# A change to a kernel

A Trainium2 kernel in raw Bass. Each change is traced through the code before it is run; then its result is given, and at the end why.

## The inputs

From the reference program:

~~~python
kernel_name = 'mk_seq_preln_d1_jaxref_r4_9b5737'
~~~

The reference program's inputs, by name, type and shape:

~~~text
L0_attn_x: float32 [8, 1024, 256]
L0_attn_mem: float32 [64, 256]
L0_attn_wq: float32 [256, 256]
L0_attn_wk: float32 [256, 256]
L0_attn_wv: float32 [256, 256]
L0_attn_wo: float32 [256, 256]
L0_attn_w1: float32 [1024, 256]
L0_attn_b1: float32 [1024]
L0_attn_w2: float32 [256, 1024]
L0_attn_b2: float32 [256]
L0_attn_lin1: float32 [256, 256]
L0_attn_lin2: float32 [256, 256]
L0_attn_alpha: float32 []
L0_attn_theta: float32 []
L0_ffn_gate_w: float32 [8, 256]
L0_ffn_gate_b: float32 [8]
L0_ffn_W1: float32 [8, 256, 1024]
L0_ffn_b1: float32 [8, 1024]
L0_ffn_W2: float32 [8, 1024, 256]
L0_ffn_b2: float32 [8, 256]
~~~

## The kernel

This version passes the check below. Parts that the changes do not touch are left out, as marked.

~~~python
import numpy as np
import concourse.bass as bass
from concourse import mybir
from concourse.alu_op_type import AluOpType as ALU
from contextlib import ExitStack
F32 = mybir.dt.float32
F32R = mybir.dt.float32r
BF16 = mybir.dt.bfloat16
I32 = mybir.dt.int32
U16 = mybir.dt.uint16
ACTF = mybir.ActivationFunctionType
AX = mybir.AxisListType
P = 128
B, S, D = 8, 1024, 256
HID = 1024
# ... lines 16 to 18 left out
NBLK = NT // P
GRP = 4
NGRP = NBLK // GRP
NPAIR = NBLK // 2
KC = D // P
HC = HID // P
E, TOPK = 8, 2
ROUTED = 4 * 512
CAP = -(-5 * ROUTED * TOPK // (4 * E))
NSLOT = E * CAP
SLOTS = TOPK * NSLOT
ROW = D + 4
CLEAR = 5
# ... lines 32 to 35 left out
NCH = len(SIZES)
NZ = 3
OUTSIDE = 65536.0
SB = CAP // P
# ... lines 40 to 59 left out
    def at(self, *key):
        n = self.count.get(key if len(key) > 1 else key[0], 0)
        return self.sem, self.base + n * self.step if n else 0
# ... lines 63 to 69 left out
    def wait_ge(self, sem, value):
        if value > self.seen.get(sem.num, 0):
            self.engine.wait_ge(sem, value)
            self.seen[sem.num] = value
# ... lines 74 to 92 left out
MEM_BLOCK = -1
# ... lines 94 to 154 left out
def attention_phase(nc, io, sems, shared, next_xT, next_b1, oT_out):
    with ExitStack() as ctx:
        made = []
        def sb(name, shape, dt=F32):
            return ctx.enter_context(nc.sbuf_tensor(name, shape, dt))
        def ps(name, shape, dt=F32):
            return ctx.enter_context(nc.psum_tensor(name, shape, dt))
        def signal(name, events, step=1):
            made.append(Signal(sems, name, events, step))
            return made[-1]
# ... lines 165 to 168 left out
        ident, masks = sb("a_ident", [P, P]), sb("a_masks", [P, 3, 2 * P])
# ... lines 170 to 173 left out
        mv = [sb(f"ln_mv{i}", [P, GRP, 2]) for i in range(2)]
        rstd = [sb(f"ln_rstd{i}", [P, 2, GRP]) for i in range(2)]
# ... lines 176 to 197 left out
        x_v = io["x"].rearrange("(g j p) d -> g p j d", j=GRP, p=P)
# ... lines 199 to 203 left out
        groups, turns = range(NGRP), range(MEM_BLOCK, NBLK)
# ... lines 205 to 219 left out
        xT_high = signal("xT_high", kinds["x"])
# ... lines 221 to 228 left out
        xT_low, prob_made = signal("xT_low", kinds["x"]), signal("prob_made", turns)
# ... lines 230 to 256 left out
        def tensor(e):
            pe = Engine(e)
            def transpose_x(G, h):
                s, n = slot(G), min(2, blocks(G))
                ps_x = bank("x", G, h)[:].rearrange("p (k t) -> p k t", k=KC)
# ... lines 262 to 349 left out
        def scalar(e):
            act = Engine(e)
            def copy_x(G, h):
                n = min(2, blocks(G))
                cols = slice(2 * h * P, (2 * h + n) * P)
                ps_x = bank("x", G, h)[:].rearrange("p (k t) -> p k t", k=KC)
# ... lines 356 to 436 left out
        def vector(e):
            dve = Engine(e)
            def norm_stats(G, part):
                s, src = G % 2, x_g[G % 2]
# ... lines 441 to 455 left out
            def norm_apply(G, part):
                s, src = G % 2, x_g[G % 2]
# ... lines 458 to 472 left out
            def round_x(G, h):
# ... lines 474 to 477 left out
                ps_x = bank("x", G, h)[:].rearrange("p (k t) -> p k t", k=KC)
# ... lines 479 to 600 left out
        def sync(e):
# ... lines 602 to 639 left out
            for a in TURNS:
# ... lines 641 to 658 left out
                if a == NBLK - GRP:
# ... lines 660 to 664 left out
                    sp.wait_ge(*xT_low.at(NGRP - 2, 1))
                    e.dma_start(shared.pair_xT(0), io["xT_d"][0]).then_inc(*next_xT(0))
                    sp.wait_ge(*xT_out[1].at(NGRP - 1, 1))
                    sp.wait_ge(*xT_low.at(NGRP - 1, 1))
                    e.dma_start(shared.xT[1][:], io["b1"]).then_inc(*next_b1(0))
# ... lines 670 to 673 left out
            block.gpsimd(gpsimd)
            block.sync(sync)
        sems.give_back(made)
class Routed:
    def __init__(self, sb, sems):
        self.rows = [sb(f"xn2_{i}", [P, GRP, ROW]) for i in range(3)]
        self.slot = [sb(f"scatter_rows{i}", [P, TOPK, GRP], I32) for i in range(2)]
        self.ident = sb("r_ident", [P, P])
        self.w2 = sb("r_w2_h", [P, HC, D], F32R), sb("r_w2_l", [P, HC, D], F32R)
        self.out = [[Signal(sems, f"rows_out{k}{i}", [(C, j) for C in range(i, NCH, 3) for j in range(SIZES[C])], 16, new=True)
                     for i in range(3)] for k in range(TOPK)]
    def landed(self, k, C):
        return self.out[k][C % 3].at(C, SIZES[C] - 1) if C >= 0 else (self.out[k][0].sem, 0)
    def scatter(self, e, io, k, C):
        for j in range(SIZES[C]):
            e.indirect_dma_start(
                io["xbuf_d"][k], bass.IndirectOffsetOnAxis(ap=self.slot[C % 2][:, k, j:j + 1], axis=0), self.rows[C % 3][:, j], None,
                bounds_check=NSLOT - 1, oob_is_err=False).then_inc(*self.out[k][C % 3](C, j))
# ... lines 692 to 698 left out
def gradient_banks():
    z = [("z", g, i) for g in range(TILES) for i in range(2)]
    out = [("hT", g, i) for g in range(2) for i in range(2)] + [("pred", 0), ("dT", 0)]
    for p in range(1, PAIRS):
# ... lines 703 to 710 left out
        g1 = [("g1", p - 1, t) for t in range(4)]
# ... lines 712 to 721 left out
def parts_of(C):
    return [slice(0, 2), slice(2, 4)] if C == NCH - 1 else [slice(0, GRP)]
def final_part(C):
    return C, len(parts_of(C)) - 1
# ... lines 726 to 731 left out
def gradient_phase(nc, io, sems, shared, halves, g1, g2, b1n, b2n, first_xT, b1_in, oT_out, chunk_in):
    with ExitStack() as ctx:
        made = []
        def sb(name, shape, dt=F32):
            return ctx.enter_context(nc.sbuf_tensor(name, shape, dt))
        def ps(name, shape, dt=F32):
            return ctx.enter_context(nc.psum_tensor(name, shape, dt))
        def signal(name, events, step=1):
            made.append(Signal(sems, name, events, step))
            return made[-1]
        hf = [sb(f"h_full{i}", [P, HID]) for i in range(2)]
        rest = [sb("silu_rest", [P, HID]), shared.oT]
        sp = shared.x + [sb(f"silu_slope{i}", [P, HID]) for i in (2, 3)]
# ... lines 745 to 750 left out
        ident, row_scale, b2c = sb("g_ident", [P, P]), sb("mem_row_scale", [P, P]), sb("b2_col", [P, KC])
        b1 = shared.xT[1]
# ... lines 753 to 777 left out
        cols = [slice(0, 512), slice(512, 1024)]
# ... lines 779 to 784 left out
        rows_out = signal("rows_out", range(SLOTS // P // CLEAR), 16)
# ... lines 786 to 801 left out
        xT_low, xn_low = signal("g_xT_low", pairs), signal("g_xn_low", pairs)
# ... lines 803 to 810 left out
        xT_high, xn_high = signal("g_xT_high", pairs), signal("g_xn_high", pairs)
# ... lines 812 to 953 left out
        def scalar(e):
# ... lines 955 to 1003 left out
            def round_hT(p, b):
                g = 2 * p + b
                for half in range(2):
                    src = bank("hT", g, half)[:].rearrange("p (k t) -> p k t", k=4)
# ... lines 1008 to 1015 left out
            def round_dp(p):
                n = blocks_of(p)
                src = bank("dT", p)[:, 0:n * D].rearrange("p (b d) -> p b d", b=n)
# ... lines 1019 to 1103 left out
        def vector(e):
# ... lines 1105 to 1132 left out
            def rest_hT(p, b):
                g = 2 * p + b
                for half in range(2):
                    ks = slice(4 * half, 4 * half + 4)
                    src = bank("hT", g, half)[:].rearrange("p (k t) -> p k t", k=4)
# ... lines 1138 to 1165 left out
            def rest_dp(p):
                n = blocks_of(p)
                src = bank("dT", p)[:, 0:n * D].rearrange("p (b d) -> p b d", b=n)
# ... lines 1169 to 1188 left out
                e.tensor_tensor(dst, bank("g1", p, t)[:], dst, ALU.add).then_inc(*g1_added(p, t))
# ... lines 1190 to 1204 left out
                e.scalar_tensor_tensor(dst, bank("g1", NPAIR, t)[:], rates[:, 3:4], dst, ALU.mult, ALU.add).then_inc(*g1_added(NPAIR, t))
# ... lines 1206 to 1356 left out
        def sync(e):
# ... lines 1358 to 1366 left out
            def move_words(g):
# ... lines 1368 to 1370 left out
                e.dma_start(wordsT[b][:], hT_f[b][:].bitcast(U16), transpose=True).then_inc(*words_moved[b](g))
# ... lines 1372 to 1376 left out
            e.dma_start(ident[:], io["ident"]).then_inc(*ident_in(0))
# ... lines 1378 to 1381 left out
                e.dma_start(sp[2 + k][:], w2_v[:, k]).then_inc(*w2_in[k](0))
            for p in range(2):
                load_xn(p)
                load_oT(p)
            xbuf_rows = [x.rearrange("(p a) d -> p (a d)", p=P) for x in io["xbuf_d"]]
            width, parts_n = CLEAR * ROW, NSLOT // P // CLEAR
            sp_.wait_ge(*zeroed.at("g1"))
            sp_.wait_ge(*oT_in[1].at(1))
            for n in range(SLOTS // P // CLEAR):
                e.dma_start(xbuf_rows[n // parts_n][:, n % parts_n * width:(n % parts_n + 1) * width],
                            g1[:].rearrange("p a b -> p (a b)")[:, 0:width]).then_inc(*rows_out(n))
            e.dma_start(rates[:, 0:2], io["rates"]).then_inc(*rates_in(0))
            e.dma_start(b1c[:], io["b1c"]).then_inc(*b1c_in(0))
            load_xT(2)
            load_xn(2)
            for p in range(1, NPAIR):
# ... lines 1398 to 1412 left out
            sp_.wait_ge(*xT_low.at(NPAIR))
# ... lines 1414 to 1427 left out
    for C in range(NCH):
# ... lines 1429 to 1431 left out
def merge_phase(nc, io, sems, shared, routed, halves, g1, g2, b1n, b2n, chunk_in, first_w1, first_w2):
    with ExitStack() as ctx:
        made = []
        def sb(name, shape, dt=F32):
            return ctx.enter_context(nc.sbuf_tensor(name, shape, dt))
        def ps(name, shape, dt=F32):
            return ctx.enter_context(nc.psum_tensor(name, shape, dt))
        def signal(name, events, step=1, new=False):
            made.append(Signal(sems, name, events, step, new))
            return made[-1]
# ... lines 1442 to 1446 left out
        ident, before_f = routed.ident, sb("m_before_f", [P, P])
        earlier, ones = sb("m_before", [P, P], BF16), sb("m_ones", [P, P], BF16)
        experts = sb("expert_ids", [P, E])
        neg_half = sb("m_neg_half", [P, GRP])
        counts = sb("expert_counts", [P, TOPK, E])
# ... lines 1452 to 1458 left out
        hh, hl = sb("m_hh", [P, HC, T], F32R), sb("m_hl", [P, HC, T], F32R)
        om = sb("memT", [P, KC, T])
# ... lines 1461 to 1467 stand in the diff
        mx, sm = sb("router_max", [P, GRP]), sb("router_sum", [P, 2, GRP])
        top = sb("router_top", [P, GRP, 8])
        idx = sb("router_idx", [P, GRP, 8], mybir.dt.uint32)
        idf = sb("router_idf", [P, TOPK, GRP])
        hot = sb("router_hot", [P, TOPK, GRP, E], BF16)
        pos_e, pos = sb("router_pos_e", [P, TOPK, GRP, E]), sb("router_pos", [P, TOPK, GRP])
        keep = sb("router_keep", [P, TOPK, GRP])
        slots, slots2 = sb("router_slot", [P, TOPK, GRP]), sb("router_slot2", [P, TOPK, GRP])
        sidx = routed.slot
        tokens = sb("token_numbers", [P, NBLK])
        ps_z = [ps(f"m_ps_z{i}", [P, T]) for i in range(NZ)]
        ps_o = [ps(f"m_ps_o{i}", [P, T]) for i in range(2)]
        ps_r = ps("m_ps_r", [P, GRP, D])
        ps_s = ps("m_ps_s", [P, 512])
        ps_l, ps_c = ps_s[:, 0:GRP * E], ps_s[:, GRP * E:]
        x_v = io["x"].rearrange("(b p) d -> p b d", p=P)
# ... lines 1484 to 1491 left out
        tails = [(C, n) for C in chunks for n in range(len(parts_of(C)))]
# ... lines 1493 to 1499 left out
        merged_T, x2T_done, logits_done = (signal(n, tails) for n in ("merged_T", "x2T_done", "logits_done"))
        counts_done = signal("counts_done", chunks)
        h_made, h_low_last = signal("m_h_made", hidden_of), signal("m_h_low_last", chunks)
        xT_low, oT_low = signal("m_xT_low", chunks[1:]), signal("m_oT_low", chunks)
# ... lines 1504 to 1506 left out
        term2, merged, x1_made = (signal(f"m_{n}", tails) for n in ("term2", "merged", "x1_made"))
        stat_made, aggr_made, var_made, x2_made, numbered = (
            signal(f"m_{n}", tails) for n in ("stat", "aggr", "var", "x2", "numbered"))
# ... lines 1510 to 1514 left out
        xT_high, oT_high = signal("m_xT_high", chunks[1:]), signal("m_oT_high", chunks)
        lin_high, w2_high = signal("lin_high", range(2)), signal("m_w2_high", range(2))
        gate1_made, gate2_made = signal("gate1_made", kinds["gate1"]), signal("gate2_made", kinds["gate2"])
# ... lines 1518 to 1523 stand in the diff
        def bank(*u):
            return ps_o[turn[u] % 2]
# ... lines 1526 to 1531 left out
        def earlier_hidden(C, t, n):
            i = HC * C + t - n
            return hidden_of[i] if i >= 0 else (-1, 0)
        def low_made(C, t):
            return h_low_last.at(C) if t == HC - 1 else h_low.at(C, t)
        def tensor(e):
            pe = Engine(e)
            def hidden(C, t):
                mc, N = slice(t * P, (t + 1) * P), SIZES[C] * P
                pe.wait_ge(*xT_low.at(C))
# ... lines 1542 to 1583 left out
            def residual(C, n):
                blocks = parts_of(C)[n]
                pe.wait_ge(*merged.at(C, n))
                pe.wait_ge(*ident_in.at(0))
                pe.wait_ge(*x2T_full.at(*final_part(C - 1)))
                for j in range(blocks.start, blocks.stop):
                    for m in range(KC):
# ... lines 1591 to 1602 stand in the diff
                pe.wait_ge(*x2T_full.at(C, n))
                pe.wait_ge(*gate_in.at(0))
                pe.wait_ge(*placed.at(C - 1, 1))
                for j in range(blocks.start, blocks.stop):
                    for k in range(KC):
                        i = e.matmul(ps_l[:, j * E:(j + 1) * E], x2T[:, k, j * P:(j + 1) * P], gate[:, k], start=k == 0, stop=k == KC - 1)
# ... lines 1609 to 1620 left out
            for C in chunks:
                tail, sent = C >= 1, C >= 2
# ... lines 1623 to 1653 left out
        def scalar(e):
# ... lines 1655 to 1685 left out
            def round_xT(C):
                act.wait_ge(*chunk_in[C % 2].at(C, final_pair(C)))
                act.wait_ge(*z_done.at(C - 1, HC - 1))
                e.activation(xTh[:, :, 0:SIZES[C] * P], xT_f[C % 2][:, :, 0:SIZES[C] * P], ACTF.Copy).then_inc(*xT_high(C))
            def round_oT(C):
                act.wait_ge(*oT_in[C % 2].at(C, final_pair(C)))
                act.wait_ge(*gate1_done.at(C - 1, 1))
                e.activation(oTh[:, :, 0:SIZES[C] * P], oT[C % 2][:, :, 0:SIZES[C] * P], ACTF.Copy).then_inc(*oT_high(C))
            def round_lin(n):
                act.wait_ge(*lin_in[n].at(0))
                e.activation(lin[n][0][:], lin_f[n][:], ACTF.Copy).then_inc(*lin_high(n))
            def round_w2(k):
                r = slice(4 * k, 4 * k + 4)
                e.activation(w2h[:, r], g2[:, r], ACTF.Copy).then_inc(*w2_high(k))
            def copy_x2T(C, n):
                blocks = parts_of(C)[n]
                dst = x2T[:].rearrange("p m (j t) -> p m j t", t=P)[:, :, blocks]
                src = ps_r[:].rearrange("p j (m t) -> p m j t", m=KC)[:, :, blocks]
# ... lines 1704 to 1709 stand in the diff
                e.activation(pr[:, 0:SIZES[C]], lg[:, 0:SIZES[C]], ACTF.Exp).then_inc(*exp_made(C))
            for C in chunks:
                tail = C >= 1
# ... lines 1713 to 1715 left out
                if tail:
# ... lines 1717 to 1741 left out
                memory_out(C, 0)
                if C + 1 < NCH:
# ... lines 1744 to 1749 stand in the diff
            for n in range(2):
                gate2_part(NCH - 1, n)
            for k in range(KC):
                act.wait_ge(*first_w1.at(0))
                act.wait_ge(*z_done.at(NCH - 1, HC - 1))
# ... lines 1755 to 1760 stand in the diff
                act.wait_ge(*first_w2.at(0))
                act.wait_ge(*om_done.at(NCH - 1, 1))
                e.activation(w2h[:, r], g2[:, r], ACTF.Copy).then_inc(*e_w2_high(k))
        def vector(e):
            dve = Engine(e)
            def hidden(C, t):
                r = (HC * C + t) % NZ
# ... lines 1768 to 1770 left out
                e.scalar_tensor_tensor(hf[r][:, 0:N], ps_z[r][:, 0:N], b1n[:, t:t + 1], sig[r][:, 0:N], ALU.add, ALU.mult).then_inc(*h_made(C, t))
            def rest_hidden(C, t):
                dve.wait_ge(*h_high.at(C, t))
                N = SIZES[C] * P
                e.tensor_tensor(hl[:, t, 0:N], hf[(HC * C + t) % NZ][:, 0:N], hh[:, t, 0:N], ALU.subtract).then_inc(*h_low_last(C))
            def first_term(C):
                dve.wait_ge(*gate1_made.at(C, 1))
                e.tensor_tensor(ga[:], ga[:], oT[C % 2][:], ALU.mult).then_inc(*term1(C))
# ... lines 1779 to 1805 left out
            def residual(C, n):
# ... lines 1807 to 1810 left out
                dve.wait_ge(*x2_made.at(*final_part(C - 2)))
                e.tensor_tensor(x1[s][:, blocks], ps_r[:, blocks], x_t[s][:, blocks], ALU.add).then_inc(*x1_made(C, n))
            def norm_stats(C, n):
# ... lines 1814 to 1816 left out
                dve.wait_ge(*aggr_made.at(*final_part(C - 1)))
# ... lines 1818 to 1821 left out
                dve.wait_ge(*x2_made.at(*final_part(C - 1)))
                for j in js:
                    i = e.bn_aggr(mv[:, j], stats[:, j])
                i.then_inc(*aggr_made(C, n))
                dve.wait_ge(*aggr_made.at(C, n))
# ... lines 1827 to 1839 stand in the diff
            def router(C):
                n, wide = SIZES[C], [P, SIZES[C], E]
                src = ps_l.rearrange("p (j x) -> p j x", x=E)
                dve.wait_ge(*logits_done.at(*final_part(C)))
                dve.wait_ge(*gate_b_in.at(0))
                dve.wait_ge(*lg_shifted.at(C - 1))
                e.tensor_tensor(lg[:, 0:n], src[:, 0:n], gate_b[:].unsqueeze(1).broadcast_to(wide), ALU.add).then_inc(*lg_made(C))
# ... lines 1847 to 1850 left out
                e.tensor_tensor(lg[:, 0:n], lg[:, 0:n], mx[:, 0:n].unsqueeze(2).broadcast_to(wide), ALU.subtract).then_inc(*lg_shifted(C))
            def choose(C):
                n, wide = SIZES[C], [P, SIZES[C], E]
                dve.wait_ge(*exp_made.at(C))
                e.tensor_reduce(sm[:, 0, 0:n], pr[:, 0:n], AX.X, ALU.add).then_inc(*chosen(C, 0))
# ... lines 1856 to 1858 left out
                e.tensor_tensor(pr[:, 0:n], pr[:, 0:n], sm[:, 1, 0:n].unsqueeze(2).broadcast_to(wide), ALU.mult).then_inc(*chosen(C, 2))
# ... lines 1860 to 1879 left out
            def dispatch(C):
# ... lines 1881 to 1884 left out
                for k in range(TOPK):
                    src = ps_c[:, 0:n * n_hot].rearrange("p (j k x) -> p j k x", k=TOPK, x=E)[:, :, k]
# ... lines 1887 to 1889 left out
                e.tensor_tensor(counts[:], counts[:], ps_c[:, n * n_hot:(n + 1) * n_hot].rearrange("p (k x) -> p k x", x=E),
                                ALU.add).then_inc(*placed(C, 1))
                e.tensor_tensor(pos_e[:, :, 0:n], pos_e[:, :, 0:n], hot[:, :, 0:n], ALU.mult).then_inc(*placed(C, 2))
                dve.wait_ge(*placed.at(C, 2))
                e.tensor_reduce(pos[:, :, 0:n], pos_e[:, :, 0:n], AX.X, ALU.add).then_inc(*placed(C, 3))
                dve.wait_ge(*placed.at(C, 3))
                e.tensor_scalar(keep[:, :, 0:n], pos[:, :, 0:n], float(CAP), None, ALU.is_lt).then_inc(*placed(C, 4))
                e.scalar_tensor_tensor(slots[:, :, 0:n], idf[:, :, 0:n], float(CAP), pos[:, :, 0:n], ALU.mult, ALU.add).then_inc(*placed(C, 5))
                dve.wait_ge(*placed.at(C, 4))
                e.tensor_scalar(slots2[:, :, 0:n], keep[:, :, 0:n], -OUTSIDE, OUTSIDE, ALU.mult, ALU.add).then_inc(*placed(C, 6))
                dve.wait_ge(*placed.at(C, 6))
                for k in range(TOPK):
# ... lines 1902 to 1908 stand in the diff
                if tail:
                    first_term(C - 1)
                hidden(C, 0)
                hidden(C, 1)
                if tail:
                    second_term(C - 1, 0)
                hidden(C, 2)
                if tail:
# ... lines 1917 to 1972 left out
            for k in range(2):
                r = slice(4 * k, 4 * k + 4)
                dve.wait_ge(*e_w2_high.at(k))
                e.tensor_tensor(w2l[:, r], g2[:, r], w2h[:, r], ALU.subtract)
        def gpsimd(e):
            pool = Engine(e)
            def rest_hidden(C, t):
                pool.wait_ge(*h_high.at(C, t))
                N = SIZES[C] * P
                e.tensor_tensor(hl[:, t, 0:N], hf[(HC * C + t) % NZ][:, 0:N], hh[:, t, 0:N], ALU.subtract).then_inc(*h_low(C, t))
            def root(C, n):
                blocks = parts_of(C)[n]
                pool.wait_ge(*var_made.at(C, n))
                pool.wait_ge(*const_set.at(1))
                e.tensor_tensor(rstd[:, 1, blocks], rstd[:, 0, blocks], neg_half[:, blocks], ALU.pow).then_inc(*rstd_made(C, n))
# ... lines 1988 to 1998 stand in the diff
                for t in range(HC - 1):
                    rest_hidden(C, t)
                if C >= 1:
                    root(C - 1, 0)
                if C >= 2:
                    for k in range(TOPK):
# ... lines 2005 to 2009 left out
        def sync(e):
            sp = Engine(e)
            def load_oT(C):
                sp.wait_ge(*merged.at(*final_part(C - 2)))
                for h, pair in chunk_pairs(C):
                    e.dma_start(oT[C % 2][:, :, 2 * h * P:(2 * h + 2) * P], io["oT_d"][pair]).then_inc(*oT_in[C % 2](C, h))
            def load_x(C):
                sp.wait_ge(*x1_made.at(*final_part(C - 2)))
                e.dma_start(x_t[C % 2][:, 0:SIZES[C]], x_v[:, chunk_blocks(C)]).then_inc(*x_in[C % 2](C))
# ... lines 2019 to 2031 left out
            for C in chunks:
# ... lines 2033 to 2042 left out
                if C + 2 < NCH:
                    sp.wait_ge(*xT_low.at(C))
# ... lines 2045 to 2055 left out
ROUNDS = TOPK * E
def expert_phase(nc, io, sems, shared, routed, s1, s2, w1_in, w2_in):
    with ExitStack() as ctx:
        made = []
        def sb(name, shape, dt=F32):
            return ctx.enter_context(nc.sbuf_tensor(name, shape, dt))
        def ps(name, shape, dt=F32):
            return ctx.enter_context(nc.psum_tensor(name, shape, dt))
# ... lines 2064 to 2074 stand in the diff
        ys = sb("e_ys", [P, SB, D])
        rows = sb("token_rows", [P, SB, D])
        empty = sb("slot_empty", [P, SB])
# ... lines 2078 to 2084 stand in the diff
        groups = [others if i else first for i in range(ROUNDS)]
        rounds = range(ROUNDS)
        ups = [(i, t) for i in rounds for t in range(HC)]
        halves_of = [(i, k) for i in rounds for k in range(2)]
# ... lines 2089 to 2133 stand in the diff
                pe.wait_ge(*w1_low.at(i, KC - 1))
                pe.wait_ge(*h_full.at(*before(i, t, 2)))
                for s in range(2):
                    cols = slice(s * HALF, (s + 1) * HALF)
                    x = matmul_split(e, out[:, s, 0:HALF], [(w1h[:, k, mc], w1l[:, k, mc]) for k in range(KC)],
                                     [(xh[:, k, cols], xl[:, k, cols]) for k in range(KC)])
                x.then_inc(*up_done(i, t))
            def down(i, b, half):
                rows_b, ks, out = slice(b * P, (b + 1) * P), range(4 * half, 4 * half + 4), turn(i, b)
                if half == 0:
                    n = SB * i + b - 2
                    pe.wait_ge(*y_made.at(n // SB, n % SB))
                pe.wait_ge(*h_low.at(i, ks[-1]))
                pe.wait_ge(*w2_low.at(i, half))
                x = matmul_split(e, out, [(hh[:, k, rows_b], hl[:, k, rows_b]) for k in ks],
# ... lines 2149 to 2168 stand in the diff
            act = Engine(e)
            def round_w1(i):
                for k in range(KC):
                    act.wait_ge(*w1_in.at(i))
                    act.wait_ge(*up_done.at(i - 1, HC - 1))
                    e.activation(w1h[:, k], s1[:, k], ACTF.Copy).then_inc(*w1_high(i, k))
            def round_w2(i, k):
                r = slice(4 * k, 4 * k + 4)
                act.wait_ge(*w2_in.at(i))
# ... lines 2178 to 2187 stand in the diff
                act.wait_ge(*h_low.at(*before(i, t, NHF)))
                e.activation(hf[(HC * i + t) % NHF][:].rearrange("p (s n) -> p s n", s=2), ps_z[t % 2][:, :, 0:HALF],
                             ACTF.Relu, bias=b1[:, i % E, t:t + 1]).then_inc(*h_full(i, t))
            for n in range(len(groups[0])):
                round_slots(0, n)
            for i in rounds:
                for t in range(HC):
# ... lines 2195 to 2197 left out
                if i + 1 < ROUNDS:
# ... lines 2199 to 2201 left out
        def vector(e):
            dve = Engine(e)
            def rest_w1(i):
                for k in range(KC):
                    dve.wait_ge(*w1_high.at(i, k))
                    e.tensor_tensor(w1l[:, k], s1[:, k], w1h[:, k], ALU.subtract).then_inc(*w1_low(i, k))
            def rest_w2(i, k):
                r = slice(4 * k, 4 * k + 4)
# ... lines 2210 to 2232 stand in the diff
                dve.wait_ge(*y_done.at(i - 1, SB - 1))
                e.tensor_copy(hh[:, t], h[:]).then_inc(*h_high(i, t))
                dve.wait_ge(*h_high.at(i, t))
                e.tensor_tensor(hl[:, t], h[:], hh[:, t], ALU.subtract).then_inc(*h_low(i, t))
            def add_bias(i, b):
                dve.wait_ge(*rows_in.at(i, SB - 1))
                dve.wait_ge(*prob_made.at(i))
                dve.wait_ge(*b2_in.at(0))
                e.scalar_tensor_tensor(rows[:, b], b2[:, i % E], prob[i % 2][:, b:b + 1], rows[:, b],
                                       ALU.mult, ALU.add).then_inc(*rows_made(i, b))
            def weigh(i, b):
                dve.wait_ge(*y_done.at(i, b))
                dve.wait_ge(*rows_made.at(i, b))
                dve.wait_ge(*rows_out.at(i - 1, SB - 1))
                e.scalar_tensor_tensor(ys[:, b], turn(i, b), prob[i % 2][:, b:b + 1], rows[:, b], ALU.mult, ALU.add).then_inc(*y_made(i, b))
# ... lines 2248 to 2272 left out
        def gpsimd(e):
            pool = Engine(e)
            def gather(i):
                pool.wait_ge(*token_made.at(i))
                pool.wait_ge(*cleared.at(0))
                pool.wait_ge(*y_made.at(i - 1, SB - 1))
                pool.wait_ge(*rows_out.at(i - 1, SB - 1))
# ... lines 2280 to 2283 left out
            def scatter(i):
                for b in range(SB):
                    pool.wait_ge(*y_made.at(i, b))
                    e.indirect_dma_start(
                        io["out"], bass.IndirectOffsetOnAxis(ap=token[i % 2][:, b:b + 1], axis=0), ys[:, b], None,
                        bounds_check=NT - 1, oob_is_err=False).then_inc(*rows_out(i, b))
            for C in range(NCH - 2, NCH):
                routed.scatter(e, io, 1, C)
            e.memset(rows[:], 0.0).then_inc(*cleared(0))
            for i in rounds:
                gather(i)
                scatter(i)
        def sync(e):
# ... lines 2297 to 2311 stand in the diff
            def load_w2(i):
                sp.wait_ge(*w2_low.at(i - 1, 1))
                e.dma_start(s2[:], io["W2"][i % E].rearrange("(c p) n -> p c n", p=P)).then_inc(*w2_in(i))
            load_slots(0)
            e.dma_start(b1[:], io["eb1"]).then_inc(*b1_in(0))
# ... lines 2317 to 2320 left out
            for i in rounds:
                if i and i + 1 < ROUNDS:
                    load_w2(i + 1)
                if i + 2 < ROUNDS:
                    load_w1(i + 2)
                    load_slots(i + 2)
            sp.wait_ge(*rows_out.at(ROUNDS - 1, SB - 1))
# ... lines 2328 to 2333 left out
        sems.give_back(made)
def build(nc, io):
    io["xn_d"] = nc.dram_tensor("xn_d", [NPAIR + 1, P, 2, D], F32).ap()
    io["xT_d"] = nc.dram_tensor("xT_d", [NPAIR + 1, P, KC, 2 * P], F32).ap()
    io["oT_d"] = nc.dram_tensor("oT_d", [NPAIR + 1, P, KC, 2 * P], F32).ap()
    io["xbuf_d"] = [nc.dram_tensor(f"xbuf_d{k}", [NSLOT, ROW], F32).ap() for k in range(TOPK)]
    with ExitStack() as ctx:
        def sb(name, shape, dt=F32):
            return ctx.enter_context(nc.sbuf_tensor(name, shape, dt))
        sems = Semaphores(nc, ctx)
        shared = Shared(sb)
        next_xT, next_b1 = Signal(sems, "next_xT", [0], 16), Signal(sems, "next_b1", [0], 16)
        chunk_in = [Signal(sems, f"chunk_in{i}", [(C, h) for C in range(i, NCH, 2) for h, _ in chunk_pairs(C)], 16) for i in range(2)]
        w1_in, w2_in = Signal(sems, "e_w1_in", range(TOPK * E), 16), Signal(sems, "e_w2_in", range(TOPK * E), 16)
        oT_out = Signal(sems, "oT_out", [(G, h) for G in (MEM, *range(NGRP)) for h in range((blocks(G) + 1) // 2)], 16)
        attention_phase(nc, io, sems, shared, next_xT, next_b1, oT_out)
        g1, g2 = sb("new_w1T", [P, KC, HID]), sb("new_w2T", [P, HC, D])
        b1n, b2n = sb("new_b1", [P, HC]), sb("new_b2", [P, KC])
        halves = [sb(f"halves_{k}", [P, HC * 2 * P], F32R) for k in ("h", "l")]
        gradient_phase(nc, io, sems, shared, halves, g1, g2, b1n, b2n, next_xT, next_b1, oT_out, chunk_in)
        routed = Routed(sb, sems)
        merge_phase(nc, io, sems, shared, routed, halves, g1, g2, b1n, b2n, chunk_in, w1_in, w2_in)
        expert_phase(nc, io, sems, shared, routed, g1, g2, w1_in, w2_in)
# ... lines 2357 to 2367 left out
    io = {"x": a["L0_attn_x"].reshape(NT, D), "memp": np.zeros((P, D), np.float32)}
# ... lines 2369 to 2394 left out
    io = {k: nc.dram_tensor("in_" + k, v.shape, F32, kind="ExternalInput").ap() for k, v in arrays.items()}
# ... lines 2396 to 2399 left out
~~~

## The check

Each version is built for the chip and then run in the instruction-level simulator with its race detector on. The run must end, and the outputs must be finite and agree with the reference within bounds. A version can fail by a data race, a semaphore race, a deadlock, NaN or inf, wrong values, a read of memory that it has not written, or a refusal by the build. The simulator fills memory that was never written with NaN and refuses most reads of bytes that still belong to an earlier tile.

## Change 1, to the kernel above

~~~diff
--- before.py
+++ after.py
@@ -1461,7 +1461,8 @@
         omh, oml = (t[:, 2 * KC * D:2 * KC * D + KC * T].rearrange("p (k t) -> p k t", k=KC) for t in shared.keys)
         ga, gb = sb("gate1", [P, KC, T]), sb("gate2", [P, KC, T])
         x1 = [sb("x1_0", [P, GRP, D]), shared.oT[:].rearrange("p (j d) -> p j d", j=GRP)]
-        x2 = routed.rows
+        rows = routed.rows
+        x2 = sb("xn2_full", [P, GRP, D])
         x2T = sb("xn2T", [P, KC, T])
         stats, mv, rstd = sb("m_stats", [P, GRP, 6]), sb("m_mv", [P, GRP, 2]), sb("m_rstd", [P, 2, GRP])
         lg, pr = sb("logits", [P, GRP, E]), sb("router_probs", [P, GRP, E])
@@ -1518,6 +1519,7 @@
         om_high = signal("m_om_high", kinds["om"])
         e_w1_high, e_w2_high = signal("m_e_w1_high", range(KC)), signal("m_e_w2_high", range(2))
         x2T_full, exp_made = signal("x2T_full", tails), signal("m_exp_made", chunks)
+        x2_split = signal("m_x2_split", tails)
         const_set = signal("m_const_set", range(4))
         h_low = signal("m_h_low", [(C, t) for C, t in hidden_of if t < HC - 1])
         rstd_made = signal("m_rstd_made", tails)
@@ -1591,12 +1593,12 @@
                         i = e.transpose(ps_r[:, j, m * P:(m + 1) * P], ga[:, m, j * P:(j + 1) * P], ident[:])
                 i.then_inc(*merged_T(C, n))
             def transpose_x2(C, n):
-                z, blocks = x2[C % 3], parts_of(C)[n]
+                blocks = parts_of(C)[n]
                 pe.wait_ge(*x2_made.at(C, n))
                 pe.wait_ge(*x1_made.at(C, n))
                 for j in range(blocks.start, blocks.stop):
                     for m in range(KC):
-                        i = e.transpose(ps_r[:, j, m * P:(m + 1) * P], z[:, j, m * P:(m + 1) * P], ident[:])
+                        i = e.transpose(ps_r[:, j, m * P:(m + 1) * P], x2[:, j, m * P:(m + 1) * P], ident[:])
                 i.then_inc(*x2T_done(C, n))
             def router(C, n):
                 blocks = parts_of(C)[n]
@@ -1704,6 +1706,13 @@
                 act.wait_ge(*x2T_done.at(C, n))
                 act.wait_ge(*logits_done.at(*final_part(C - 1)))
                 e.activation(dst, src, ACTF.Copy).then_inc(*x2T_full(C, n))
+            def split_x2(C, n):
+                blocks = parts_of(C)[n]
+                act.wait_ge(*x2_made.at(C, n))
+                for k in range(TOPK):
+                    act.wait_ge(*routed.landed(k, C - 3))
+                e.activation(rows[C % 3][:, blocks, 0:D].bitcast(U16).rearrange("p j (s n) -> p j s n", s=2),
+                             x2[:, blocks].bitcast(U16).rearrange("p j (n s) -> p j s n", s=2), ACTF.Copy).then_inc(*x2_split(C, n))
             def exponent(C):
                 act.wait_ge(*lg_shifted.at(C))
                 act.wait_ge(*chosen.at(C - 1, 4))
@@ -1744,6 +1753,7 @@
                     round_oT(C + 1)
                 if tail:
                     copy_x2T(C - 1, 0)
+                    split_x2(C - 1, 0)
                 memory_out(C, 1)
                 if tail:
                     exponent(C - 1)
@@ -1755,6 +1765,8 @@
                 e.activation(w1h[:, k], g1[:, k], ACTF.Copy).then_inc(*e_w1_high(k))
             for n in range(2):
                 copy_x2T(NCH - 1, n)
+            for n in range(2):
+                split_x2(NCH - 1, n)
             exponent(NCH - 1)
             for k in range(2):
                 r = slice(4 * k, 4 * k + 4)
@@ -1827,13 +1839,15 @@
                 dve.wait_ge(*rstd_made.at(*final_part(C - 1)))
                 e.tensor_scalar(rstd[:, 0, blocks], mv[:, blocks, 1], EPS, None, ALU.add).then_inc(*var_made(C, n))
             def norm_apply(C, n):
-                y, z, blocks = x1[C % 2], x2[C % 3], parts_of(C)[n]
+                y, z, blocks = x1[C % 2], rows[C % 3], parts_of(C)[n]
                 dve.wait_ge(*rstd_made.at(C, n))
+                dve.wait_ge(*x2T_done.at(*final_part(C - 1)))
+                dve.wait_ge(*x2_split.at(*final_part(C - 1)))
+                for j in range(blocks.start, blocks.stop):
+                    i = e.tensor_scalar(x2[:, j], y[:, j], mv[:, j, 0:1], rstd[:, 1, j:j + 1], ALU.subtract, ALU.mult)
+                i.then_inc(*x2_made(C, n))
                 for k in range(TOPK):
                     dve.wait_ge(*routed.landed(k, C - 3))
-                for j in range(blocks.start, blocks.stop):
-                    i = e.tensor_scalar(z[:, j, 0:D], y[:, j], mv[:, j, 0:1], rstd[:, 1, j:j + 1], ALU.subtract, ALU.mult)
-                i.then_inc(*x2_made(C, n))
                 dve.wait_ge(*tokens_in.at(0))
                 dve.wait_ge(*const_set.at(3))
                 e.tensor_copy(z[:, blocks, D], tokens[:, C * GRP + blocks.start:C * GRP + blocks.stop]).then_inc(*numbered(C, n))
@@ -1902,7 +1916,7 @@
                     dve.wait_ge(*routed.landed(k, C - 2))
                 e.tensor_tensor(sidx[C % 2][:, :, 0:n], slots[:, :, 0:n], slots2[:, :, 0:n], ALU.add)
                 dve.wait_ge(*const_set.at(3))
-                e.tensor_tensor(x2[C % 3][:, 0:n, D + 1:D + 1 + TOPK], top[:, 0:n, 0:TOPK],
+                e.tensor_tensor(rows[C % 3][:, 0:n, D + 1:D + 1 + TOPK], top[:, 0:n, 0:TOPK],
                                 keep[:, :, 0:n].rearrange("p k j -> p j k"), ALU.mult).then_inc(*placed(C, 7))
             for C in chunks:
                 tail, sent = C >= 1, C >= 2
@@ -1988,11 +2002,12 @@
             def scatter(C, k):
                 pool.wait_ge(*placed.at(C, 7))
                 pool.wait_ge(*numbered.at(*final_part(C)))
+                pool.wait_ge(*x2_split.at(*final_part(C)))
                 routed.scatter(e, io, k, C)
             e.memset(ones[:], 1.0).then_inc(*const_set(0))
             e.memset(neg_half[:], -0.5).then_inc(*const_set(1))
             e.memset(counts[:], 0.0).then_inc(*const_set(2))
-            for t in x2:
+            for t in rows:
                 i = e.memset(t[:, :, D:], 0.0)
             i.then_inc(*const_set(3))
             for C in chunks:
@@ -2064,11 +2079,13 @@
         def signal(name, events, step=1, new=False):
             made.append(Signal(sems, name, events, step, new))
             return made[-1]
-        ident, b1 = routed.ident, sb("e_b1", [P, E, HC])
+        b1 = sb("e_b1", [P, E, HC])
         b2 = sb("e_b2", [P, E, D])
         w1h, w1l = shared.w1
         w2h, w2l = routed.w2
-        xs = [sb(f"slots{i}", [P, SB, ROW]) for i in range(2)]
+        tail = [sb(f"slot_tail{i}", [P, SB, ROW - D]) for i in range(2)]
+        words = [sb(f"slot_words{i}", [P, 2 * KC, CAP], U16) for i in range(2)]
+        xf = sb("slotsT_full", [P, KC, CAP])
         xh, xl = sb("slotsT_h", [P, KC, CAP], F32R), sb("slotsT_l", [P, KC, CAP], F32R)
         hf = [sb(f"e_hf{i}", [P, CAP]) for i in range(NHF)]
         hh, hl = sb("e_hh", [P, HC, CAP], F32R), sb("e_hl", [P, HC, CAP], F32R)
@@ -2078,7 +2095,6 @@
         token = [sb(f"slot_token{i}", [P, SB], I32) for i in range(2)]
         prob = [sb(f"slot_prob{i}", [P, SB]) for i in range(2)]
         ps_z = [ps(f"e_ps_z{i}", [P, 2, 512]) for i in range(2)]
-        ps_x = ps("e_ps_x", [P, 4 * D])
         ps_y = [ps(f"e_ps_y{i}", [P, 512]) for i in range(2)]
         x_v = [x.rearrange("(i b p) d -> i p b d", b=SB, p=P) for x in io["xbuf_d"]]
         first, others = ([0, 1], [2, 3], [4]), ([0, 1, 2, 3], [4])
@@ -2089,45 +2105,30 @@
         groups_of = [(i, n) for i in rounds for n in range(len(groups[i]))]
         rows_of = [(i, b) for i in rounds for b in range(SB)]
         b1_in, b2_in = (signal(f"e_{n}_in", [0], 16) for n in ("b1", "b2"))
-        slots_in = [signal(f"slots_in{i}", range(i or 2, ROUNDS, 2), 16) for i in range(2)]
+        slots_in = [signal(f"slots_in{i}", [(r, b) for r in range(i or 2, ROUNDS, 2) for b in range(SB)], 16) for i in range(2)]
         first_in = [signal(f"first_slots_in{b}", [0], 16) for b in range(SB)]
+        tail_in = [signal(f"slot_tail_in{i}", range(i, ROUNDS, 2), 16) for i in range(2)]
         rows_in, rows_out = (signal(n, rows_of, 16, new=True) for n in ("token_rows_in", "token_rows_out"))
-        xT_done, up_done, y_done = signal("e_xT_done", groups_of), signal("up_done", ups), signal("e_y_done", rows_of)
+        up_done, y_done = signal("up_done", ups), signal("e_y_done", rows_of)
         rows_made = signal("e_rows_made", rows_of)
         empty_made, token_made, prob_made = (signal(n, rounds) for n in ("empty_made", "token_made", "prob_made"))
         w1_low, w2_low = signal("e_w1_low", halves_of[2:]), signal("e_w2_low", halves_of[2:])
         xT_low, h_high, h_low = signal("e_xT_low", groups_of), signal("e_h_high", ups), signal("e_h_low", ups)
         y_made = signal("y_made", rows_of)
         w1_high, w2_high = signal("e_w1_high", halves_of[2:]), signal("e_w2_high", halves_of[2:])
-        xT_high, h_full = signal("e_xT_high", groups_of), signal("e_h_full", ups)
+        joined, xT_high, h_full = signal("e_joined", groups_of), signal("e_xT_high", groups_of), signal("e_h_full", ups)
         cleared = signal("e_cleared", [0])
         def before(i, t, n):
             return ups[HC * i + t - n] if HC * i + t >= n else (-1, 0)
         def final_group(i):
             return i, len(groups[i]) - 1
-        def slots_bank(i, n):
-            if i == 0 and n:
-                return ps_x[:, 2 * D:] if n == 1 else ps_y[0]
-            return ps_x
-        def group_view(i, n):
+        def slots_of(i, n):
             bs = groups[i][n]
-            src = slots_bank(i, n)[:, 0:KC * len(bs) * P].rearrange("p (a m t) -> p m a t", m=KC, t=P)
-            return slice(bs[0], bs[-1] + 1), src
+            return slice(bs[0] * P, (bs[-1] + 1) * P)
         def turn(i, b):
             return ps_y[(SB * i + b) % 2][:, 0:D]
         def tensor(e):
             pe = Engine(e)
-            def transpose_slots(i, n):
-                bs, out = groups[i][n], slots_bank(i, n)
-                pe.wait_ge(*slots_in[i % 2].at(i))
-                if i:
-                    pe.wait_ge(*(xT_low.at(i, n - 1) if n else xT_low.at(*final_group(i - 1))))
-                for a, b in enumerate(bs):
-                    if i == 0:
-                        pe.wait_ge(*first_in[b].at(0))
-                    for m in range(KC):
-                        x = e.transpose(out[:, (a * KC + m) * P:(a * KC + m + 1) * P], xs[i % 2][:, b, m * P:(m + 1) * P], ident[:])
-                x.then_inc(*xT_done(i, n))
             def up(i, t):
                 mc, out = slice(t * P, (t + 1) * P), ps_z[t % 2]
                 pe.wait_ge(*xT_low.at(*final_group(i)))
@@ -2149,20 +2150,14 @@
                                  [(w2h[:, k], w2l[:, k]) for k in ks], half == 0, half == 1)
                 if half:
                     x.then_inc(*y_done(i, b))
-            for n in range(len(groups[0])):
-                transpose_slots(0, n)
             for i in rounds:
                 for t in range(HC):
                     up(i, t)
                 down(i, 0, 0)
                 down(i, 1, 0)
-                if i + 1 < ROUNDS:
-                    transpose_slots(i + 1, 0)
                 down(i, 0, 1)
                 down(i, 1, 1)
                 for b in range(2, SB):
-                    if i + 1 < ROUNDS and b == SB - 1:
-                        transpose_slots(i + 1, 1)
                     down(i, b, 0)
                     down(i, b, 1)
         def scalar(e):
@@ -2178,10 +2173,18 @@
                 act.wait_ge(*y_done.at(i - 1, SB - 1))
                 e.activation(w2h[:, r], s2[:, r], ACTF.Copy).then_inc(*w2_high(i, k))
             def round_slots(i, n):
-                bs, src = group_view(i, n)
-                act.wait_ge(*xT_done.at(i, n))
+                cols = slots_of(i, n)
+                if i:
+                    act.wait_ge(*slots_in[i % 2].at(i, SB - 1))
+                else:
+                    for b in groups[0][n]:
+                        act.wait_ge(*first_in[b].at(0))
+                act.wait_ge(*xT_low.at(*final_group(i - 1)))
+                e.activation(xf[:].bitcast(U16).rearrange("p k (t s) -> p s k t", s=2)[:, :, :, cols],
+                             words[i % 2][:].rearrange("p (s k) t -> p s k t", s=2)[:, :, :, cols], ACTF.Copy).then_inc(*joined(i, n))
+                act.wait_ge(*joined.at(i, n))
                 act.wait_ge(*up_done.at(i - 1, HC - 1))
-                e.activation(xh[:].rearrange("p m (b t) -> p m b t", t=P)[:, :, bs], src, ACTF.Copy).then_inc(*xT_high(i, n))
+                e.activation(xh[:, :, cols], xf[:, :, cols], ACTF.Copy).then_inc(*xT_high(i, n))
             def up(i, t):
                 act.wait_ge(*up_done.at(i, t))
                 act.wait_ge(*b1_in.at(0))
@@ -2210,23 +2213,19 @@
                 dve.wait_ge(*w2_high.at(i, k))
                 e.tensor_tensor(w2l[:, r], s2[:, r], w2h[:, r], ALU.subtract).then_inc(*w2_low(i, k))
             def slot_tokens(i):
-                x = xs[i % 2]
-                dve.wait_ge(*slots_in[i % 2].at(i))
-                if i == 0:
-                    for b in range(SB):
-                        dve.wait_ge(*first_in[b].at(0))
+                x = tail[i % 2]
+                dve.wait_ge(*tail_in[i % 2].at(i))
                 dve.wait_ge(*token_made.at(i - 1))
-                e.tensor_scalar(empty[:], x[:, :, D], 0.0, OUTSIDE, ALU.is_equal, ALU.mult).then_inc(*empty_made(i))
+                e.tensor_scalar(empty[:], x[:, :, 0], 0.0, OUTSIDE, ALU.is_equal, ALU.mult).then_inc(*empty_made(i))
                 dve.wait_ge(*empty_made.at(i))
                 dve.wait_ge(*rows_out.at(i - 2, SB - 1))
-                e.scalar_tensor_tensor(token[i % 2][:], x[:, :, D], -1.0, empty[:], ALU.add, ALU.add).then_inc(*token_made(i))
+                e.scalar_tensor_tensor(token[i % 2][:], x[:, :, 0], -1.0, empty[:], ALU.add, ALU.add).then_inc(*token_made(i))
                 dve.wait_ge(*y_made.at(i - 2, SB - 1))
-                e.tensor_copy(prob[i % 2][:], x[:, :, D + 1 + i // E]).then_inc(*prob_made(i))
+                e.tensor_copy(prob[i % 2][:], x[:, :, 1 + i // E]).then_inc(*prob_made(i))
             def rest_slots(i, n):
-                bs, src = group_view(i, n)
+                cols = slots_of(i, n)
                 dve.wait_ge(*xT_high.at(i, n))
-                e.tensor_tensor(xl[:].rearrange("p m (b t) -> p m b t", t=P)[:, :, bs], src,
-                                xh[:].rearrange("p m (b t) -> p m b t", t=P)[:, :, bs], ALU.subtract).then_inc(*xT_low(i, n))
+                e.tensor_tensor(xl[:, :, cols], xf[:, :, cols], xh[:, :, cols], ALU.subtract).then_inc(*xT_low(i, n))
             def up(i, t):
                 h = hf[(HC * i + t) % NHF]
                 dve.wait_ge(*h_full.at(i, t))
@@ -2297,15 +2296,15 @@
             sp = Engine(e)
             def load_slots(i):
                 if i >= 2:
-                    sp.wait_ge(*xT_done.at(*final_group(i - 2)))
+                    sp.wait_ge(*joined.at(*final_group(i - 2)))
                 sp.wait_ge(*prob_made.at(i - 2))
                 for C in range(NCH - 3, NCH):
                     sp.wait_ge(*routed.landed(i // E, C))
-                if i:
-                    e.dma_start(xs[i % 2][:], x_v[i // E][i % E]).then_inc(*slots_in[i % 2](i))
-                else:
-                    for b in range(SB):
-                        e.dma_start(xs[0][:, b], x_v[0][0][:, b]).then_inc(*first_in[b](0))
+                x = x_v[i // E][i % E]
+                for b in range(SB):
+                    arrived = slots_in[i % 2](i, b) if i else first_in[b](0)
+                    e.dma_start(words[i % 2][:, :, b * P:(b + 1) * P], x[:, b, 0:D].bitcast(U16), transpose=True).then_inc(*arrived)
+                e.dma_start(tail[i % 2][:], x[:, :, D:]).then_inc(*tail_in[i % 2](i))
             def load_w1(i):
                 sp.wait_ge(*w1_low.at(i - 1, KC - 1))
                 e.dma_start(s1[:], io["W1"][i % E].rearrange("(c p) n -> p c n", p=P)).then_inc(*w1_in(i))
~~~

### Trace

1. The hunks, in order:
- Merge buffers: `x2` becomes its own tile `xn2_full` [P, 4, 256] F32 (4096 B per partition). The routed triple is renamed `rows`.
- New ScalarE signal `x2_split`, one event per tail.
- `transpose_x2` reads the single `x2`.
- New ScalarE `split_x2` copies 16-bit words from `x2` to `rows[C % 3][:, :, 0:D]`, called in the chunk loop and twice after it.
- `norm_apply` writes `x2` under two new waits; its `landed` waits move below.
- `dispatch`, pool `scatter` and the memset use `rows`; `scatter` waits for `x2_split`.
- Expert buffers: `xs`, `ps_x` and `ident` go; `tail`, `words` and `xf` come.
- Signals: `slots_in` gets SB events per round, `tail_in` and `joined` are new, `xT_done` goes.
- PE transposes go. `round_slots`, `slot_tokens` and `rest_slots` read the new tiles.
- `load_slots` issues five DMA transposes and one tail load.

2. Word layout at the writer. `x2[:, blocks].bitcast(U16)` is [P, j, 512]; under `"p j (n s) -> p j s n"`, s=0 is the low half of feature n and s=1 the high half. The target `rows[...][:, blocks, 0:D].bitcast(U16)` under `(s n)` puts low halves at words 0..255 and high halves at 256..511. Each row slice is contiguous in its last dim (row pitch 260 words of 4 B), so the cast has 512 elements. Both sides have a partition dim and three free dims. ScalarE computes in fp32 internally, as the Trainium skill states on its ScalarE page; 0..65535 is exact there, so the copy preserves the bits. The destination is SBUF, so the PSUM rule on narrow writes does not apply.

3. Layout at the reader. CAP = ceil(5·2048·2/32) = 640, SB = 5. `x[:, b, 0:D].bitcast(U16)` is [128, 512]; transposed it is 512 by 128, placed in `words[i % 2][:, :, b * P:(b + 1) * P]`, [128, 4, 128]. Word column 128c + p goes to partition p, chunk c. Chunks 0 and 1 are low halves of features 0..127 and 128..255; chunks 2 and 3 are high halves. The join reads `"p (s k) t -> p s k t"`, so s picks low or high, and writes `"p k (t s) -> p s k t"` of `xf`, so low comes first. `xf[p, k, t]` is feature 128k + p of slot t, which is what `xh[:, k, cols]` held before. The layout agrees.

4. Is the transpose legal? The DMA page requires HWDGE, an SBUF destination, 2-byte elements, a multiple of 16 partitions and 32-byte alignment. The issuer is `sp`, U16 is 2 bytes, there are 128 rows, and the column offset is b·256 B with a chunk pitch of 1280 B. U16 with `transpose=True` also stands in `move_words`, there from SBUF rather than DRAM. All slot transposes come from one queue, and the gpsimd DMAs beside them are plain scatters and gathers, so two transposing streams never meet. Whether the builder minds the strided middle destination dim is not stated; the listed constraints do not exclude it.

5. Merge races on `x2`. The writer is DVE `norm_apply(C)`; the readers are PE `transpose_x2(C)` and ScalarE `split_x2(C)`. Before chunk 1 is written, DVE waits for `x2T_done.at(*final_part(0))` and `x2_split.at(*final_part(0))`, both readers. At C = 0 the key (-1, 0) gives 0. At the last chunk, parts 0 and 1 write blocks 0:2 and 2:4, so the second does not touch what the first part's readers use. `i.then_inc(*x2_made(C, n))` sits on the last block's instruction, as it did before. Closed.

6. Races on `rows`. Buffer C % 3 was last read by the scatters of C-3. ScalarE waits for `routed.landed(k, C - 3)` for both k before its write. DVE waits for the same before `z[:, blocks, D]`, and the later probability write follows on DVE. The ScalarE write and the DVE token write are unordered, yet columns 0:D and D.. are disjoint bytes. The pool scatter waits for `placed` 7, `numbered` and the final `x2_split`, so all three writers precede it. The pad columns come from the memset over `rows`.

7. Can the new waits form a cycle in merge? In ScalarE iteration C, `split_x2(C-1, 0)` stands behind `copy_x2T(C-1, 0)`, which already needs `x2T_done` and hence `x2_made(C-1)`. Its `landed(k, C-4)` needs the pool scatters of C-4, issued in iteration C-2. Those need `x2_split(C-4)`, from ScalarE iteration C-3. All point backwards. At the end, both `copy_x2T(NCH-1, n)` precede both splits. DVE's apply of (NCH-1, 1) needs only the split of NCH-2, from the last loop iteration, so it does not wait for the late ones. The k=1 scatters of the last two chunks move into the expert phase, and nothing in merge waits for them: the furthest `landed` is NCH-4. No cycle.

8. Semaphore `slots_in`. Round 1 gives 5 increments of 16 and the wait is for 80, the full count; round 3 waits for 160. Could round 3's DMAs fill round 1's count? `load_slots(3)` first waits for `joined.at(*final_group(1))`, and that join waited for 80. Round 0 uses one semaphore per block, `first_in[b]`. `tail_in` is guarded by `prob_made.at(i - 2)`, whose DVE wait for the earlier tail precedes it. Closed.

9. Reuse in expert. `words[i % 2]` is reloaded after the final `joined` of i-2. `tail` is reloaded after `prob_made(i-2)`, the last of its three readers on in-order DVE. `xf` for round i is written after `xT_low.at(*final_group(i - 1))`; that DVE subtraction itself follows `xT_high`, so both readers of `xf` are done. ScalarE's own read-after-write has `act.wait_ge(*joined.at(i, n))`. `xh` waits for `up_done(i-1, HC-1)`, and `xl` follows through `xT_high`. PE `up` waits for the final `xT_low`. In a later group ScalarE writes other columns of `xf` while DVE reads the earlier group's; the bytes are disjoint.

10. Deadlock in expert. The call site of `round_slots(i + 1, n)` is left out. Formerly it depended on `xT_done(i + 1)`, which PE issued after all `up(i, t)`; the new dependence is on slots, `xT_low(i)` and `up_done(i, HC-1)`, all implied by the old one. SP's `load_slots(i + 2)` waits for `joined(i)`, which precedes `up(i, 0)`, in place of `xT_done(i)`. Not later in the graph.

11. Never-written memory. Unscattered slots are cleared by the `xbuf_rows` DMAs, so their words join to 0.0. The tail indices 0 and `1 + i // E` equal old columns D and D + 1 + k. The five column blocks cover all 640 columns of `words`. `ident` loses its uses in the printed expert code.

12. Space. Merge grows by 4096 B. Expert drops 10400 B of `xs` and gains 160 + 10240 + 5120, net +5120 B; PSUM shrinks by two banks. The totals cannot be formed, because many allocations are left out.

13. Weighing. No printed line gives a race, cycle or wrong word order. The riskiest new access is ScalarE's write into `rows[C % 3]`, closed by its `landed(k, C - 3)` waits and by the scatter's `x2_split` wait. What remains is a refusal over space or the DRAM transpose, for which no printed line speaks. The forecast is a pass.

Verdict before the run: it passes the check (chance of passing: 77 in 100).

### Result

The version produced NaN or inf.

~~~text
NonfiniteError: xn2_0 has 74 nan elements, 0.22235576923076922%
~~~

## Trying a fix

The message counts 74 nan elements in `xn2_0`, and 0.22235576923076922% is 74 of 33280 = 128 · 260: one `self.rows[C % 3][:, j]`, the source of one scatter. No feature need be NaN. `split_x2` packs halves of different features together, so words 0 to 255 hold 128 · 128 = 16384 pairs of low halves per block. Read as F32, a pair whose upper half has all eight exponent bits set is NaN or inf; near-random bits do that about once in 256, some 64 times. `split_x2` set this off, while `scatter` still names the rows F32. The repair must move the same bytes under an integer dtype on both sides, since a dtype mismatch would ask for a cast. I32 keeps ROW, the offsets and the bound. The loads already name the words U16, and the tail columns stay real floats, so no other printed place needs it.

~~~diff
--- before.py
+++ after.py
@@ -688,5 +688,6 @@
         for j in range(SIZES[C]):
             e.indirect_dma_start(
-                io["xbuf_d"][k], bass.IndirectOffsetOnAxis(ap=self.slot[C % 2][:, k, j:j + 1], axis=0), self.rows[C % 3][:, j], None,
+                io["xbuf_d"][k].bitcast(I32), bass.IndirectOffsetOnAxis(ap=self.slot[C % 2][:, k, j:j + 1], axis=0),
+                self.rows[C % 3][:, j].bitcast(I32), None,
                 bounds_check=NSLOT - 1, oob_is_err=False).then_inc(*self.out[k][C % 3](C, j))
 def blocks_of(p):
~~~

Both sides of the scatter become I32 with 260 elements per row, so the bytes, row pitch, slot bound and semaphore counts stay as they are, and packed words are no longer judged as floats. No space is added. The features are still checked as floats where `xf` rebuilds them. What remains is whether an indirect destination takes a bitcast DRAM view, and the slot transposes, which this failure may have hidden. A pass is the likelier end. Chance of passing: 80 in 100.

The patched version passed the check.

The run confirms that the simulator takes the same scatter once both sides are I32, an indirect DRAM destination included, and that the slot transposes hid no second fault; the patched version was not run on a chip. The patch moves the same bytes in the same order, so it only quiets the check. It gives up the float test of the token and probability columns in this scatter; the change itself stays whole.

## Why change 1 failed

The simulator tests a DMA operand by the dtype that the access names (the tile's own, unless a bitcast changes it), even where only bytes move. That follows from the message and the repair, not from a printed rule. Before the change `rows` held whole, finite fp32 features.

A chip should be unharmed (not run): by the Trainium skill's DMA page the default operation is a memcpy, and, float32r destinations apart, a cast happens only where source and destination dtypes differ; both were F32. Only the checker objects.

The trace in hindsight. Steps 2 and 6 stopped short; the false sentence that bears on the failure is in step 13. Step 7 has another, without effect here: "the furthest `landed` is NCH-4". `dispatch(C)` waits for `routed.landed(k, C - 2)`, so the furthest is NCH-3; the k=1 scatters of the last two chunks are still not waited for in merge. Step 2 argued that the ScalarE copy "preserves the bits" and ended there; it did not ask what the stored bits mean to the next reader under the tile's own dtype. Step 6 examined that reader, the pool scatter, only for order: "all three writers precede it".

The printed code showed the mismatch: the write goes through `rows[C % 3][:, blocks, 0:D].bitcast(U16)`, while the scatter uses `self.rows[C % 3][:, j]` with no bitcast, on a tile declared without U16. The check as stated also covers NaN. Step 11 considered only unwritten memory and zeros.

Step 13's "What remains is a refusal over space or the DRAM transpose" was therefore too narrow. The arithmetic of step 12 recounts correctly (4096 B, 10400 B, net +5120 B), and the word layout of steps 2 and 3 holds: the patched version keeps it and passes.

To carry over. When a change packs 16-bit pieces into an F32 buffer, follow every later read under the dtype that it names, DMA included: mixed low halves form NaN or inf patterns in about one of 256 fp32 words, and this simulator rejects them even where only bytes move.
